# How the GpSimd queue waits for a routed unit's result before scattering it to DRAM

A Trainium2 kernel in raw Bass, reviewed for correctness before it was run.

## The reference

~~~python
import numpy as np
import jax
import jax.numpy as jnp
def _softmax(x, axis=-1):
    return jax.nn.softmax(x, axis=axis)
def _gelu(x):
    return jax.nn.gelu(x, approximate=True)
def _silu(x):
    return jax.nn.silu(x)
def _sigmoid(x):
    return jax.nn.sigmoid(x)
def _layernorm(x, axis=-1, eps=1e-05):
    m = jnp.mean(x, axis=axis, keepdims=True)
    v = jnp.var(x, axis=axis, keepdims=True)
    return (x - m) / jnp.sqrt(v + eps)
def _scatter_add(tgt, idx, src, axis=0):
    return tgt.at[idx].add(src)
def _segment_sum(src, seg, n):
    return jax.ops.segment_sum(src, seg, n)
kernel_name = 'mk_seq_postln_d1_jaxref_r8_65a276'
def setup_inputs(seed: int=0):
    np.random.seed(seed)
    _w = jnp.asarray
    def _L0_attn_setup():
        import jax, jax.numpy as jnp
        import numpy as np
        B_SZ, SEQ, D_MODEL = (2, 64, 128)
        EXPAND, HEAD_DIM = (2, 64)
        D_INNER = EXPAND * D_MODEL
        N_HEADS = D_INNER // HEAD_DIM
        D_STATE = 64
        EPS = 1e-06
        PROJ_DIM = 2 * D_INNER + 2 * N_HEADS * D_STATE + N_HEADS
        def _rope(x, theta):
            x0, x1 = (x[..., 0::2], x[..., 1::2])
            c, s = (jnp.cos(theta), jnp.sin(theta))
            y = jnp.stack([x0 * c - x1 * s, x0 * s + x1 * c], axis=-1)
            return y.reshape(x.shape)
        key = jax.random.key(seed)
        k = jax.random.split(key, 5)
        return {'hidden': jax.random.normal(k[0], (B_SZ, SEQ, D_MODEL), jnp.float32), 'W_in': 0.02 * jax.random.normal(k[1], (D_MODEL, PROJ_DIM), jnp.float32), 'dt_bias': 0.5 * jax.random.normal(k[2], (N_HEADS,), jnp.float32), 'A_log': 0.5 * jax.random.normal(k[3], (N_HEADS,), jnp.float32), 'norm_weight': jnp.ones((D_INNER,), jnp.float32), 'W_out': 0.02 * jax.random.normal(k[4], (D_INNER, D_MODEL), jnp.float32)}
    _L0_attn_in = _L0_attn_setup()
    def _L0_ffn_setup():
        import jax, jax.numpy as jnp
        import numpy as np
        D_MODEL = 128
        D_FF = 512
        N_EXP = 8
        TOP_K = 2
        def _gelu(x):
            return jax.nn.gelu(x, approximate=False)
        key = jax.random.key(seed)
        ks = jax.random.split(key, 12)
        s = 0.02
        return {'x': jax.random.normal(ks[0], (4, 256, D_MODEL), dtype=jnp.float32), 'shared_w1': jax.random.normal(ks[1], (D_MODEL, D_FF), dtype=jnp.float32) * s, 'shared_b1': jnp.zeros((D_FF,), jnp.float32), 'shared_w2': jax.random.normal(ks[2], (D_FF, D_MODEL), dtype=jnp.float32) * s, 'shared_b2': jnp.zeros((D_MODEL,), jnp.float32), 'router_w': jax.random.normal(ks[3], (D_MODEL, N_EXP), dtype=jnp.float32) * s, 'router_b': jnp.zeros((N_EXP,), jnp.float32), 'exp_w1': jax.random.normal(ks[4], (N_EXP, D_MODEL, D_FF), dtype=jnp.float32) * s, 'exp_b1': jnp.zeros((N_EXP, D_FF), jnp.float32), 'exp_w2': jax.random.normal(ks[5], (N_EXP, D_FF, D_MODEL), dtype=jnp.float32) * s, 'exp_b2': jnp.zeros((N_EXP, D_MODEL), jnp.float32)}
    _L0_ffn_in = _L0_ffn_setup()
    _d = {'L0_attn_hidden': _L0_attn_in['hidden'], 'L0_attn_W_in': _L0_attn_in['W_in'], 'L0_attn_dt_bias': _L0_attn_in['dt_bias'], 'L0_attn_A_log': _L0_attn_in['A_log'], 'L0_attn_norm_weight': _L0_attn_in['norm_weight'], 'L0_attn_W_out': _L0_attn_in['W_out'], 'L0_ffn_shared_w1': _L0_ffn_in['shared_w1'], 'L0_ffn_shared_b1': _L0_ffn_in['shared_b1'], 'L0_ffn_shared_w2': _L0_ffn_in['shared_w2'], 'L0_ffn_shared_b2': _L0_ffn_in['shared_b2'], 'L0_ffn_router_w': _L0_ffn_in['router_w'], 'L0_ffn_router_b': _L0_ffn_in['router_b'], 'L0_ffn_exp_w1': _L0_ffn_in['exp_w1'], 'L0_ffn_exp_b1': _L0_ffn_in['exp_b1'], 'L0_ffn_exp_w2': _L0_ffn_in['exp_w2'], 'L0_ffn_exp_b2': _L0_ffn_in['exp_b2']}
    _x0 = _d['L0_attn_hidden']
    _d['L0_attn_hidden'] = jax.random.normal(jax.random.fold_in(jax.random.key(seed), 1), (8, 256, 128), dtype=_x0.dtype)
    del _x0
    return _d
def reference(L0_attn_hidden, L0_attn_W_in, L0_attn_dt_bias, L0_attn_A_log, L0_attn_norm_weight, L0_attn_W_out, L0_ffn_shared_w1, L0_ffn_shared_b1, L0_ffn_shared_w2, L0_ffn_shared_b2, L0_ffn_router_w, L0_ffn_router_b, L0_ffn_exp_w1, L0_ffn_exp_b1, L0_ffn_exp_w2, L0_ffn_exp_b2):
    def _L0_attn_ref(hidden, W_in, dt_bias, A_log, norm_weight, W_out):
        import jax, jax.numpy as jnp
        import numpy as np
        B_SZ, SEQ, D_MODEL = (2, 64, 128)
        EXPAND, HEAD_DIM = (2, 64)
        D_INNER = EXPAND * D_MODEL
        N_HEADS = D_INNER // HEAD_DIM
        D_STATE = 64
        EPS = 1e-06
        PROJ_DIM = 2 * D_INNER + 2 * N_HEADS * D_STATE + N_HEADS
        def _rope(x, theta):
            x0, x1 = (x[..., 0::2], x[..., 1::2])
            c, s = (jnp.cos(theta), jnp.sin(theta))
            y = jnp.stack([x0 * c - x1 * s, x0 * s + x1 * c], axis=-1)
            return y.reshape(x.shape)
        b, l, _ = hidden.shape
        proj = hidden @ W_in
        hn = N_HEADS * D_STATE
        z = proj[..., :D_INNER]
        xr = proj[..., D_INNER:2 * D_INNER].reshape(b, l, N_HEADS, HEAD_DIM)
        Bm = proj[..., 2 * D_INNER:2 * D_INNER + hn].reshape(b, l, N_HEADS, D_STATE)
        Cm = proj[..., 2 * D_INNER + hn:2 * D_INNER + 2 * hn].reshape(b, l, N_HEADS, D_STATE)
        dt = jax.nn.softplus(proj[..., -N_HEADS:] + dt_bias)
        A = -jnp.exp(A_log)
        alpha = jnp.exp(dt * A)
        beta = 0.5 * dt * alpha
        gamma = 0.5 * dt
        half = D_STATE // 2
        inv_freq = 1.0 / 10000.0 ** (jnp.arange(half, dtype=jnp.float32) / half)
        theta = jnp.cumsum(dt, axis=1)[..., None] * inv_freq
        Bm = _rope(Bm, theta)
        Cm = _rope(Cm, theta)
        Bp = jnp.pad(Bm[:, :-1], ((0, 0), (1, 0), (0, 0), (0, 0)))
        xp = jnp.pad(xr[:, :-1], ((0, 0), (1, 0), (0, 0), (0, 0)))
        tl = lambda t: jnp.moveaxis(t, 1, 0)
        xs = (tl(xr), tl(Bm), tl(Cm), tl(Bp), tl(xp), tl(alpha), tl(beta), tl(gamma))
        h0 = jnp.zeros((b, N_HEADS, D_STATE, HEAD_DIM), hidden.dtype)
        def step(h, inp):
            x_t, B_t, C_t, Bprev, xprev, a, bt, g = inp
            h = a[..., None, None] * h + bt[..., None, None] * jnp.einsum('bhn,bhp->bhnp', Bprev, xprev) + g[..., None, None] * jnp.einsum('bhn,bhp->bhnp', B_t, x_t)
            y = jnp.einsum('bhn,bhnp->bhp', C_t, h)
            return (h, y)
        _, ys = jax.lax.scan(step, h0, xs)
        y = jnp.moveaxis(ys, 0, 1).reshape(b, l, D_INNER)
        y = y * jax.nn.silu(z)
        rms = jnp.sqrt(jnp.mean(y * y, axis=-1, keepdims=True) + EPS)
        y = y / rms * norm_weight
        return y @ W_out
    def _L0_ffn_ref(x, shared_w1, shared_b1, shared_w2, shared_b2, router_w, router_b, exp_w1, exp_b1, exp_w2, exp_b2):
        import jax, jax.numpy as jnp
        import numpy as np
        D_MODEL = 128
        D_FF = 512
        N_EXP = 8
        TOP_K = 2
        def _gelu(x):
            return jax.nn.gelu(x, approximate=False)
        leading = x.shape[:-1]
        d = x.shape[-1]
        xf = x.reshape(-1, d)
        T = xf.shape[0]
        h_shared = _gelu(xf @ shared_w1 + shared_b1) @ shared_w2 + shared_b2
        logits = xf @ router_w + router_b
        routing = jax.nn.softmax(logits, axis=-1)
        sel_w, sel_idx = jax.lax.top_k(routing, TOP_K)
        sel_w = sel_w / (jnp.sum(sel_w, axis=-1, keepdims=True) + 1e-09)
        combine = jnp.zeros((T, N_EXP), routing.dtype)
        combine = combine.at[jnp.arange(T)[:, None], sel_idx].add(sel_w)
        residual = jnp.zeros_like(xf)
        for e in range(N_EXP):
            h = _gelu(xf @ exp_w1[e] + exp_b1[e])
            y = h @ exp_w2[e] + exp_b2[e]
            residual = residual + combine[:, e:e + 1] * y
        out = h_shared + residual
        return out.reshape(*leading, d)
    x = L0_attn_hidden
    x = _layernorm(x + _L0_attn_ref(x, L0_attn_W_in, L0_attn_dt_bias, L0_attn_A_log, L0_attn_norm_weight, L0_attn_W_out), axis=-1)
    x = _layernorm(x + _L0_ffn_ref(x, L0_ffn_shared_w1, L0_ffn_shared_b1, L0_ffn_shared_w2, L0_ffn_shared_b2, L0_ffn_router_w, L0_ffn_router_b, L0_ffn_exp_w1, L0_ffn_exp_b1, L0_ffn_exp_w2, L0_ffn_exp_b2), axis=-1)
    return x
_drawn_inputs = setup_inputs
def setup_inputs(seed=0):
    import zlib
    import numpy as np
    out = dict(_drawn_inputs(seed))
    spreads = {'L0_attn_norm_weight': (1.0, 0.2),
     'L0_ffn_shared_b1': (0.0, 0.362),
     'L0_ffn_shared_b2': (0.0, 0.1),
     'L0_ffn_router_b': (0.0, 0.1),
     'L0_ffn_exp_b1': (0.0, 0.486),
     'L0_ffn_exp_b2': (0.0, 0.1)}
    factors = {}
    for name, (base, spread) in spreads.items():
        noise = np.random.default_rng([zlib.crc32(name.encode()), seed]).standard_normal(out[name].shape)
        drawn = base * np.exp(spread * noise) if base else spread * noise
        out[name] = jnp.asarray(drawn.astype(out[name].dtype))
    for name, factor in factors.items():
        out[name] = (out[name] * factor).astype(out[name].dtype)
    return out
~~~

## The kernel before

This version passed the check below.

Parts that the change does not touch are left out, as marked.

~~~python
from contextlib import ExitStack
import numpy as np
import concourse.bass as bass
from concourse import mybir
ALU = mybir.AluOpType
ACT = mybir.ActivationFunctionType
F32 = mybir.dt.float32
F16 = mybir.dt.float16
I32 = mybir.dt.int32
U32 = mybir.dt.uint32
AX_X = mybir.AxisListType.X
P = 128
NSEQ, L = 8, 256
T = NSEQ * L
NT = T // P
H, HD = 4, 64
HALF = 32
DI = H * HD
FF, NE = 512, 8
FC = FF // P
TS = 256
NR = 2 * T // TS + NE - 1
NS0 = 4
NU = NR + T // TS
LOOP0, LOOP1 = NS0 + 2, NS0 + (NR - 3) // 2 * 2
NSEL, NPOS = 15, 7
RW = P + 4
NROW = NE * T + TS
FILL = 10
CH = 512
NCH = T // CH
Z0, X0, B0, C0, DT0 = 0, DI, 2 * DI, 3 * DI, 4 * DI
RMS_EPS, LN_EPS = 1e-6, 1e-5
MAGIC = 12582912.0
TURN = 6.283185005187988
WS = 256.0
FAR = 1e30
def build(nc, hidden, w_in, w_dt, dt_bias, a_log, norm_w, w_out, inv_freq, w1, w2, b1, b2,
          router_w, router_b, xg, yk, out):
    ctx = ExitStack()
    with ctx:
        def sb(name, shape, dt=F32):
            return ctx.enter_context(nc.sbuf_tensor(name, shape, dt))
        def sem(name):
            return ctx.enter_context(nc.semaphore(name))
        hid = sb("hid", [P, NT, RW])
        rows = sb("rows", [P, 2, 2, RW])
        hidT = sb("hidT", [P, T])
        win = sb("win", [P, 4 * DI + H])
        wdt = sb("wdt", [P, P])
        wout = sb("wout", [P, 2, P])
        vecs = sb("vecs", [P, 16])
        half = sb("half", [P, 4])
        epsr = sb("epsr", [P, 2])
        epsl = sb("epsl", [P, 4])
        rw = sb("rw", [P, NE])
        rb = sb("rb", [P, NE])
        ident = sb("ident", [P, P])
        sel = sb("sel", [P, H, P])
        ones = sb("ones", [P, L])
        dt = sb("dt", [P, T])
        cum = sb("cum", [P, T])
        cosT = sb("cosT", [P, T])
        sinT = sb("sinT", [P, T])
        sc1 = sb("sc1", [P, T])
        sc2 = sb("sc2", [P, T])
        cumK = sb("cumK", [P, NT, H])
        dtK = sb("dtK", [P, NT, H])
        gK = sb("gK", [P, NT, H])
        gx = sb("gx", [P, NT, H])
        nratio = sb("nratio", [P, NT, H])
        hTb = sb("hTb", [P, L])
        th = sb("th", [P, 2, DI])
        szr = sb("szr", [P, 4, DI])
        xs = sb("xs", [P, 4, DI])
        U = sb("U", [P, 4, L])
        V = sb("V", [P, 4, L])
        R = sb("R", [P, 4, L])
        Bm = sb("Bm", [P, H, 2, L])
        D = sb("D", [P, H, 3, P])
        E = sb("E", [P, H, 3, P])
        DI0 = sb("DI0", [P, 2, H, P])
        Pm = sb("Pm", [P, H, 3, P])
        yg = sb("yg", [P, 2, DI])
        sq = sb("sq", [P, DI])
        ssq = sb("ssq", [P, 2])
        rms = sb("rms", [P, 2])
        yT = sb("yT", [P, 2, 2, P])
        x1p = sb("x1p", [P, 2, P])
        st = sb("st", [P, 2, 6])
        mv = sb("mv", [P, 2, 2])
        rstd = sb("rstd", [P, 2])
        x1 = sb("x1", [P, 2, P])
        x1Tb = sb("x1Tb", [P, L])
        x1h = sb("x1h", [P, T], F16)
        x1l = sb("x1l", [P, T], F16)
        LR = sb("LR", [P, 6 * NE])
        lg = sb("lg", [P, 2, NE])
        dS = sb("dS", [P, 2, NE])
        d2 = sb("d2", [P, 2, NE])
        q1 = sb("q1", [P, 2, NE])
        q2 = sb("q2", [P, 2, NE])
        q3 = sb("q3", [P, 2, NE])
        o12 = sb("o12", [P, 2, 2, NE])
        chosen = sb("chosen", [P, 2, NE])
        rr = sb("rr", [P, 4, 2])
        im8 = sb("im8", [P, 2, NE])
        below = sb("below", [P, P])
        cnt = sb("cnt", [P, 2, NE])
        part0 = sb("part0", [P, NE])
        pos = sb("pos", [P, 2, NE])
        pq = sb("pq", [P, 2, 2, NE])
        pf = sb("pf", [P, 4])
        posu = sb("posu", [P, 4], U32)
        dall = sb("dall", [P, NT, NE])
        r2all = sb("r2all", [P, NT])
        ex = sb("ex", [P, NT, NE])
        wk = sb("wk", [P, 8, NT])
        tb = sb("tb", [P, 6, NE])
        tg = sb("tg", [P, NR + 1, NE])
        tg2 = sb("tg2", [P, NR + 1, NE])
        tr = sb("tr", [P, 6, NR + 1])
        iotaR = sb("iotaR", [P, NR + 1, NE])
        tabs = sb("tabs", [P, 2, NR + 1], I32)
        w1r = sb("w1r", [P, 2, FF])
        w2r = sb("w2r", [P, 2, FC * P])
        b1a = sb("b1a", [P, NE + 1, FC])
        bcur = sb("bcur", [P, 2, FC])
        b2a = sb("b2a", [1, NE + 1, P])
        b2p = sb("b2p", [1, NE + 1, 2, P], F16)
        one16 = sb("one16", [1, P], F16)
        w2p = sb("w2p", [P, NE + 1, FC, 2, P], F16)
        ws1 = sb("ws1", [P, 2, FF], F16)
        xh = sb("xh", [P, 2, TS], F16)
        xl = sb("xl", [P, 2, TS], F16)
        idall = sb("idall", [P, NR, 2], U32)
        idc = sb("idc", [P, 2, 2], U32)
        fst = sb("fst", [P, 4, 6])
        fmv = sb("fmv", [P, 4, 2])
        frs = sb("frs", [P, 4])
        fnm = sb("fnm", [P, 4])
        wy2 = sb("wy2", [P, 4, P])
        w1h = sc1[:, :].bitcast(F16).rearrange("p (e f) -> p e f", f=FF)
        w1l = sc2[:, :].bitcast(F16).rearrange("p (e f) -> p e f", f=FF)
        g = dt[:, :].rearrange("p (r f) -> p r f", r=2)
        gh = U[:, :, :].rearrange("p a b -> p (a b)").bitcast(F16).rearrange("p (r f) -> p r f", r=2)
        gl = V[:, :, :].rearrange("p a b -> p (a b)").bitcast(F16).rearrange("p (r f) -> p r f", r=2)
        xt = cum[:, 0:4 * RW].rearrange("p (r s f) -> p r s f", r=2, s=2)
        yr = cum[:, 4 * RW:4 * RW + 512].rearrange("p (r s f) -> p r s f", r=2, s=2)
        tmp = cum[:, 4 * RW + 512:4 * RW + 1024].rearrange("p (r s f) -> p r s f", r=2, s=2)
        acc = hidT[:, :].rearrange("p (n f) -> p n f", f=P)
        ytk = [tab[:, q * 1024:(q + 1) * 1024].rearrange("p (n c f) -> p n c f", n=4, c=2)
               for tab in (cosT, sinT) for q in range(2)]
        filler = Pm[:, :, :, :].rearrange("p a b c -> p (a b c)")[:, 0:FILL * RW].rearrange("p (n f) -> p n f", f=RW)
        ps = ctx.enter_context(nc.psum_tensor("ps", [P, 8, 512], F32))
        Zb = ps[:, 0, :]
        BCb = ps[:, 1:3, :].rearrange("p a b -> p (a b)").rearrange("p (f t) -> p f t", t=L)
        S0b = ps[:, 3:5, :].rearrange("p a b -> p (a b)").rearrange("p (h t) -> p h t", t=L)
        S1b = ps[:, 5, :].rearrange("p (h t) -> p h t", t=P)
        Yb = ps[:, 6, :].rearrange("p (j f) -> p j f", j=2)
        Mb = ps[:, 7, :]
        Ob = [ps[:, 4 + q, :].rearrange("p (s l d) -> p s l d", s=2, l=2) for q in range(2)]
        dtb = ps[:, 4:8, :].rearrange("p a b -> p (a b)")
        s_hid = [sem(f"s_hid{q}") for q in range(4)]
        s_w = sem("s_w")
        s_vec = sem("s_vec")
        s_rw = sem("s_rw")
        s_cst = sem("s_cst")
        s_id = sem("s_id")
        s_hT = sem("s_hT")
        s_hTc = sem("s_hTc")
        s_dtp = sem("s_dtp")
        s_abs = sem("s_abs")
        s_A = sem("s_A")
        s_Aneg = sem("s_Aneg")
        s_wo = sem("s_wo")
        s_mx = sem("s_mx")
        s_dt = sem("s_dt")
        s_gs = sem("s_gs")
        s_cum = sem("s_cum")
        s_tab = sem("s_tab")
        s_absr = sem("s_absr")
        s_cos = sem("s_cos")
        s_sin = sem("s_sin")
        s_tk = sem("s_tk")
        s_tkc = sem("s_tkc")
        s_rat = sem("s_rat")
        s_hTb = sem("s_hTb")
        s_zx = sem("s_zx")
        s_th = sem("s_th")
        s_xs = sem("s_xs")
        s_sz = sem("s_sz")
        s_bc = sem("s_bc")
        s_uv = sem("s_uv")
        s_rope = sem("s_rope")
        s_bm = sem("s_bm")
        s_cb = sem("s_cb")
        s_D = sem("s_D")
        s_Dm = sem("s_Dm")
        s_di = sem("s_di")
        s_E = sem("s_E")
        s_Em = sem("s_Em")
        s_S = sem("s_S")
        s_P = sem("s_P")
        s_pv = sem("s_pv")
        s_yg = sem("s_yg")
        s_ssq = sem("s_ssq")
        s_rm = sem("s_rm")
        s_yT = sem("s_yT")
        s_yTc = sem("s_yTc")
        s_o = sem("s_o")
        s_x1p = sem("s_x1p")
        s_st = sem("s_st")
        s_mv = sem("s_mv")
        s_rstd = sem("s_rstd")
        s_x1 = sem("s_x1")
        s_x1T = sem("s_x1T")
        s_x1Tb = sem("s_x1Tb")
        s_x1h = sem("s_x1h")
        s_x1l = sem("s_x1l")
        s_lg = sem("s_lg")
        s_lgc = sem("s_lgc")
        s_b2 = sem("s_b2")
        s_fr = sem("s_fr")
        s_fill = sem("s_fill")
        s_xrow = sem("s_xrow")
        s_rows = sem("s_rows")
        s_row1 = sem("s_row1")
        s_sel = sem("s_sel")
        s_rk = sem("s_rk")
        s_pos = sem("s_pos")
        s_xg = sem("s_xg")
        s_tb = sem("s_tb")
        s_ex = sem("s_ex")
        s_wk = sem("s_wk")
        s_we = sem("s_we")
        s_wh = sem("s_wh")
        s_wl = sem("s_wl")
        s_xt = [sem(f"s_xt{q}") for q in range(2)]
        s_turn = sem("s_turn")
        s_bc1 = sem("s_bc1")
        s_xh = sem("s_xh")
        s_xl = sem("s_xl")
        s_ida = sem("s_ida")
        s_h = sem("s_h")
        s_g = sem("s_g")
        s_gh = sem("s_gh")
        s_gl = sem("s_gl")
        s_O = sem("s_O")
        s_ob = sem("s_ob")
        s_id2 = sem("s_id2")
        s_y = sem("s_y")
        s_yk = [sem(f"s_yk{q}") for q in range(2)]
        s_ax = sem("s_ax")
        s_ytk = [sem(f"s_ytk{q}") for q in range(NCH)]
        s_wy2 = sem("s_wy2")
        s_c = sem("s_c")
        s_fst = sem("s_fst")
        s_fmv = sem("s_fmv")
        s_frs = sem("s_frs")
        s_fnm = sem("s_fnm")
        s_fin = sem("s_fin")
        s_out = sem("s_out")
        block = ctx.enter_context(nc.Block())
        NVEC = 8
        @block.sync
        def _(sp):
            hv = hidden.rearrange("(n p) d -> p n d", p=P)
            for q in range(4):
                sp.dma_start(hid[:, 4 * q:4 * q + 4, 0:P], hv[:, 4 * q:4 * q + 4, :]).then_inc(s_hid[q], 16)
            def load_expert(e):
                if not isinstance(e, int) or e > 0:
                    sp.wait_ge(s_we, 32 * e)
                if not isinstance(e, int) or e > 1:
                    sp.wait_ge(s_wl, 2 * e - 2)
                slot = bass.ds(e % 2, 1)
                src1 = w1[bass.ds(e, 1)].rearrange("o p f -> p (o f)")
                src2 = w2[bass.ds(e, 1)].rearrange("o (c p) d -> p (o c) d", p=P)
                sp.dma_start(w1r[:, slot, :].rearrange("p o f -> p (o f)"), src1).then_inc(s_we, 16)
                sp.dma_start(w2r[:, slot, :].rearrange("p o (c d) -> p (o c) d", c=FC), src2).then_inc(s_we, 16)
            sp.wait_ge(s_fr, 2)
            xf = xg.rearrange("(q p n) f -> q p n f", p=P, n=FILL)
            for q in range(NROW // (P * FILL)):
                sp.dma_start(xf[q], filler).then_inc(s_fill, 16)
            load_expert(0)
            load_expert(1)
            with sp.Fori(2, NE + 1) as e:
                load_expert(e)
            def load_rows(r, par):
                row = sp.value_load(tabs[0:1, 1, bass.ds(r, 1)], min_val=0, max_val=NROW - TS)
                sp.dma_start(xt[:, par, :, :], xg[bass.ds(row, TS), :].rearrange("(p s) f -> p s f", s=2)).then_inc(s_xt[par], 16)
            sp.wait_ge(s_tb, 13)
            sp.wait_ge(s_xg, 64 * NSEQ)
            load_rows(0, 0)
            load_rows(1, 1)
            def reload_rows(r, par):
                sp.wait_ge(s_ida, r - 1)
                sp.wait_ge(s_turn, r - 1)
                load_rows(r, par)
            with sp.Fori(1, NR // 2) as k:
                reload_rows(2 * k, 0)
                reload_rows(2 * k + 1, 1)
            reload_rows(NR - 1, (NR - 1) % 2)
            ykv = yk.rearrange("(n p c) f -> p n c f", p=P, c=2)
            sp.wait_ge(s_yk[0], 32 * ((NR + 1) // 2))
            sp.wait_ge(s_yk[1], 32 * (NR // 2))
            for c in range(NCH):
                sp.dma_start(ytk[c], ykv[:, 4 * c:4 * c + 4]).then_inc(s_ytk[c], 16)
            ov = out.rearrange("(n p) d -> p n d", p=P)
            for c in range(NCH):
                sp.wait_ge(s_fin, 4 * (c + 1))
                sp.dma_start(ov[:, 4 * c:4 * c + 4, :], acc[:, 4 * c:4 * c + 4, :]).then_inc(s_out, 16)
            sp.wait_ge(s_out, 16 * NCH)
        @block.gpsimd
        def _(pool):
            gp = nc.gpsimd
            gp.memset(filler, 0.0).then_inc(s_fr, 1)
            pool.wait_ge(s_fr, 1)
            gp.memset(filler[:, :, P:RW], float(2 * T)).then_inc(s_fr, 1)
            gp.memset(ident[:, :], 0.0).then_inc(s_cst, 1)
            gp.memset(sel[:, :, :], 0.0).then_inc(s_cst, 1)
            pool.wait_ge(s_cst, 2)
            gp.affine_select(out=ident[:, :], in_=ident[:, :], compare_op=ALU.not_equal, fill=1.0,
                             base=0, pattern=[[-1, P]], channel_multiplier=1).then_inc(s_id, 1)
            gp.affine_select(out=sel[:, :, :], in_=sel[:, :, :], compare_op=ALU.not_equal, fill=1.0,
                             base=0, pattern=[[-HALF, H], [0, P]], channel_multiplier=1).then_inc(s_id, 1)
            gp.memset(ones[:, :], 1.0).then_inc(s_cst, 1)
            gp.memset(half[:, :], -0.5).then_inc(s_cst, 1)
            gp.memset(epsr[:, :], RMS_EPS).then_inc(s_cst, 1)
            gp.memset(epsl[:, :], LN_EPS).then_inc(s_cst, 1)
            gp.memset(Bm[:, :, :, :], 0.0).then_inc(s_cst, 1)
            gp.memset(below[:, :], 1.0).then_inc(s_cst, 1)
            pool.wait_ge(s_cst, 8)
            gp.affine_select(out=below[:, :], in_=below[:, :], compare_op=ALU.is_ge, fill=0.0,
                             base=-1, pattern=[[1, P]], channel_multiplier=-1).then_inc(s_cst, 1)
            gp.iota(im8[:, :, :], pattern=[[0, 2], [1, NE]], base=-NE, channel_multiplier=0,
                    allow_small_or_imprecise_dtypes=True).then_inc(s_cst, 1)
            gp.iota(part0[:, :], pattern=[[T, NE]], base=0, channel_multiplier=0,
                    allow_small_or_imprecise_dtypes=True).then_inc(s_cst, 1)
            gp.iota(cnt[:, 0, :], pattern=[[T, NE]], base=0, channel_multiplier=0,
                    allow_small_or_imprecise_dtypes=True).then_inc(s_cst, 1)
            gp.iota(iotaR[:, :, :], pattern=[[1, NR + 1], [0, NE]], base=0, channel_multiplier=0,
                    allow_small_or_imprecise_dtypes=True).then_inc(s_cst, 1)
            gp.iota(hid[:, :, P:RW], pattern=[[2 * P, NT], [0, RW - P]], base=0, channel_multiplier=2,
                    allow_small_or_imprecise_dtypes=True).then_inc(s_cst, 1)
            gp.memset(one16[:, :], 1.0).then_inc(s_cst, 1)
            pool.wait_ge(s_dt, 4)
            gp.tensor_copy(sc1[:, T - 1:T], dt[:, T - 1:T]).then_inc(s_gs, 1)
            gp.tensor_tensor(sc1[:, 0:T - 1], dt[:, 0:T - 1], dt[:, 1:T], ALU.add).then_inc(s_gs, 1)
            def rotate(b):
                pool.wait_ge(s_uv, 2 * b + 2)
                if not isinstance(b, int) or b > 0:
                    pool.wait_ge(s_S, b)
                    pool.wait_ge(s_bm, 4 * b)
                gp.tensor_tensor(R[:, 0::2, :], U[:, 0::2, :], V[:, 1::2, :], ALU.subtract).then_inc(s_rope, 1)
                gp.tensor_tensor(R[:, 1::2, :], V[:, 0::2, :], U[:, 1::2, :], ALU.add).then_inc(s_rope, 1)
            def distances(b):
                for j in range(2):
                    if j == 1:
                        pool.wait_ge(s_D, 2 * b + 2)
                    elif not isinstance(b, int) or b > 0:
                        pool.wait_ge(s_Em, 2 * b)
                    else:
                        pool.wait_ge(s_rat, 5)
                    gp.tensor_tensor(DI0[:, j, :, :], ident[:, :].rearrange("p (o t) -> p o t", o=1).broadcast_to([P, H, P]),
                                     nratio[:, bass.ds(2 * b + j, 1), :].rearrange("p o h -> p h o").broadcast_to([P, H, P]),
                                     ALU.mult).then_inc(s_di, 1)
                for j in range(2):
                    gp.affine_select(out=D[:, :, 2 * j, :], in_=D[:, :, 2 * j, :], compare_op=ALU.is_ge,
                                     fill=FAR, base=0, pattern=[[0, H], [1, P]],
                                     channel_multiplier=-1).then_inc(s_Dm, 1)
            def diagonal(b):
                pool.wait_ge(s_E, 4 * b + 4)
                pool.wait_ge(s_di, 2 * b + 2)
                for j in range(2):
                    gp.tensor_tensor(E[:, :, 2 * j, :], E[:, :, 2 * j, :], DI0[:, j, :, :],
                                     ALU.subtract).then_inc(s_Em, 1)
            def rms_rows(b):
                pool.wait_ge(s_ssq, 2 * b + 2)
                if not isinstance(b, int) or b > 0:
                    pool.wait_ge(s_x1p, 2 * b)
                gp.tensor_tensor(rms[:, :], ssq[:, :], epsr[:, :], ALU.add).then_inc(s_rm, 1)
                pool.wait_ge(s_rm, 2 * b + 1)
                gp.tensor_tensor(rms[:, :], rms[:, :], half[:, 0:2], ALU.pow).then_inc(s_rm, 1)
            def ln_rows(b):
                pool.wait_ge(s_mv, 2 * b + 2)
                if not isinstance(b, int) or b > 0:
                    pool.wait_ge(s_x1, 2 * b)
                gp.tensor_tensor(rstd[:, :], mv[:, :, 1], epsl[:, 0:2], ALU.add).then_inc(s_rstd, 1)
                pool.wait_ge(s_rstd, 2 * b + 1)
                gp.tensor_tensor(rstd[:, :], rstd[:, :], half[:, 0:2], ALU.pow).then_inc(s_rstd, 1)
            def low_part(b):
                pool.wait_ge(s_x1h, b + 1)
                gp.tensor_tensor(x1l[:, bass.ts(b, L)], x1Tb[:, :], x1h[:, bass.ts(b, L)], ALU.subtract).then_inc(s_x1l, 1)
            def wait_for_dma(signal, count):
                if not isinstance(count, int):
                    count = pool.snap(count)
                    pool.wait_ge(s_cst, 14)
                pool.wait_ge(signal, count)
            def route_rows(b):
                if isinstance(b, int) and b == 0:
                    pool.wait_ge(s_fill, 16 * (NROW // (P * FILL)))
                pool.wait_ge(s_rows, 2 * b + 2)
                pool.wait_ge(s_pos, NPOS * (b + 1))
                gp.tensor_tensor(rows[:, 1, :, P:RW], rows[:, 1, :, P:RW], ones[:, 0:2 * (RW - P)].rearrange("p (j f) -> p j f", j=2),
                                 ALU.add).then_inc(s_row1, 1)
                wait_for_dma(s_row1, b + 1)
                for c in range(2):
                    for j in range(2):
                        gp.indirect_dma_start(
                            out=xg, out_offset=bass.IndirectOffsetOnAxis(ap=posu[:, 2 * c + j:2 * c + j + 1], axis=0),
                            in_=rows[:, c, j, :], in_offset=None).then_inc(s_xg, 16)
            def step(k):
                if live(k, -1):
                    rms_rows(k - 1)
                if live(k, 1):
                    rotate(k + 1)
                    distances(k + 1)
                if live(k, -1):
                    ln_rows(k - 1)
                if live(k, 1):
                    diagonal(k + 1)
                if live(k, -1):
                    low_part(k - 1)
                if live(k, -3):
                    route_rows(k - 3)
            steps(pool, step)
            def unit(n, par):
                if routed(n):
                    r = n - NS0
                    wait_for_dma(s_y, n + 1)
                    for s in range(2):
                        gp.indirect_dma_start(
                            out=yk, out_offset=bass.IndirectOffsetOnAxis(ap=idc[:, par, s:s + 1], axis=0),
                            in_=yr[:, par, s, :], in_offset=None,
                            bounds_check=2 * T - 1, oob_is_err=False).then_inc(s_yk[par], 16)
                else:
                    i = shared_index(n)
                    pool.wait_ge(s_y, n + 1)
                    gp.tensor_tensor(acc[:, 2 * i:2 * i + 2, :], acc[:, 2 * i:2 * i + 2, :], hid[:, 2 * i:2 * i + 2, 0:P],
                                     ALU.add).then_inc(s_ax, 1)
            units(pool, unit)
            for c in range(NCH):
                pool.wait_ge(s_wk, 9)
                if c > 0:
                    pool.wait_ge(s_c, 5 * c)
                pool.wait_ge(s_ytk[c], 16)
                gp.tensor_tensor(wy2[:, :, :], ytk[c][:, :, 1, :],
                                 wk[:, 7, 4 * c:4 * c + 4].rearrange("p (n o) -> p n o", o=1).broadcast_to([P, 4, P]),
                                 ALU.mult).then_inc(s_wy2, 1)
                pool.wait_ge(s_fmv, 4 * c + 4)
                if c > 0:
                    pool.wait_ge(s_fin, 4 * c)
                gp.tensor_tensor(frs[:, :], fmv[:, :, 1], epsl[:, :], ALU.add).then_inc(s_frs, 1)
                pool.wait_ge(s_frs, 2 * c + 1)
                gp.tensor_tensor(frs[:, :], frs[:, :], half[:, :], ALU.pow).then_inc(s_frs, 1)
        @block.scalar
        def _(act):
            ac = nc.scalar
            act.dma_start(wdt[:, :], w_dt).then_inc(s_w, 16)
            act.dma_start(win[:, :], w_in).then_inc(s_w, 16)
            act.dma_start(vecs[:, 0:1], dt_bias).then_inc(s_vec, 16)
            act.dma_start(vecs[:, 1:2], inv_freq).then_inc(s_vec, 16)
            act.dma_start(vecs[:, 2:6], a_log).then_inc(s_vec, 16)
            act.dma_start(vecs[:, 6:8], norm_w).then_inc(s_vec, 16)
            act.dma_start(wout[:, :, :], w_out.rearrange("(c p) d -> p c d", p=P)).then_inc(s_vec, 16)
            act.dma_start(rw[:, :], router_w).then_inc(s_rw, 16)
            act.dma_start(rb[:, :], router_b).then_inc(s_rw, 16)
            act.dma_start(b1a[:, :, :], b1).then_inc(s_rw, 16)
            act.dma_start(b2a[:, :, :], b2).then_inc(s_rw, 16)
            act.wait_ge(s_vec, 80)
            ac.activation(vecs[:, 8:12], vecs[:, 2:6], ACT.Exp).then_inc(s_A, 1)
            act.wait_ge(s_dtp, 4)
            ac.activation(sc1[:, :], dtb, ACT.Abs, bias=vecs[:, 0:1]).then_inc(s_abs, 1)
            act.wait_ge(s_abs, 1)
            ac.activation(sc2[:, :], sc1[:, :], ACT.Exp, scale=-1.0).then_inc(s_abs, 1)
            act.wait_ge(s_abs, 2)
            for q in range(4):
                ac.activation(sc2[:, q * 512:(q + 1) * 512], sc2[:, q * 512:(q + 1) * 512], ACT.Ln,
                              bias=1.0).then_inc(s_abs, 1)
            act.wait_ge(s_tab, 3)
            ac.activation(sinT[:, :], sc2[:, :], ACT.Sin, scale=-TURN).then_inc(s_sin, 1)
            ac.activation(cosT[:, :], sc2[:, :], ACT.Abs).then_inc(s_absr, 1)
            act.wait_ge(s_absr, 1)
            act.wait_ge(s_Aneg, 2)
            ac.activation(cosT[:, :], cosT[:, :], ACT.Sin, scale=-TURN, bias=vecs[:, 12:13]).then_inc(s_cos, 1)
            def next_tile(b):
                if not isinstance(b, int) or b > 0:
                    act.wait_ge(s_zx, 2 * b)
                    act.wait_ge(s_bc, b)
                ac.copy(hTb[:, :], hidT[:, bass.ts(b, L)]).then_inc(s_hTb, 1)
            def gate(b, j):
                act.wait_ge(s_zx, 2 * b + j + 1)
                if not isinstance(b, int) or b > 0:
                    act.wait_ge(s_sz, 2 * b + j - 1)
                ac.activation(th[:, j, :], Zb[:, 0:DI], ACT.Tanh, scale=0.5).then_inc(s_th, 1)
            def mask(b):
                act.wait_ge(s_rope, 2 * b + 2)
                if not isinstance(b, int) or b > 0:
                    act.wait_ge(s_S, b)
                else:
                    act.wait_ge(s_cst, 7)
                for h in range(H):
                    rows = slice(HALF * h, HALF * h + HALF)
                    ac.copy(Bm[rows, h, :, :], R[rows, 0:2, :]).then_inc(s_bm, 1)
            def exponentials(b):
                act.wait_ge(s_Dm, 2 * b + 2)
                if not isinstance(b, int) or b > 0:
                    act.wait_ge(s_P, 2 * b)
                for h in range(H):
                    ac.activation(E[:, h, :, :], D[:, h, :, :], ACT.Exp, scale=vecs[:, 2 + h:3 + h]).then_inc(s_E, 1)
            def squares(b):
                act.wait_ge(s_yg, b + 1)
                if not isinstance(b, int) or b > 0:
                    act.wait_ge(s_rm, 2 * b)
                for j in range(2):
                    ac.activation(sq[:, :], yg[:, j, :], ACT.Square, scale=DI ** -0.5, accum_out=ssq[:, j:j + 1]).then_inc(s_ssq, 1)
                    act.wait_ge(s_ssq, 2 * b + j + 1)
            def copy_yT(b):
                act.wait_ge(s_yT, b + 1)
                ac.copy(yT[:, :, :, :].rearrange("p j c t -> p (j c t)"), Mb).then_inc(s_yTc, 1)
            def copy_x1T(b):
                act.wait_ge(s_x1T, b + 1)
                if not isinstance(b, int) or b > 0:
                    act.wait_ge(s_x1l, b)
                ac.copy(x1Tb[:, :], Mb[:, 0:L]).then_inc(s_x1Tb, 1)
                act.wait_ge(s_x1Tb, b + 1)
                ac.copy(x1h[:, bass.ts(b, L)], x1Tb[:, :]).then_inc(s_x1h, 1)
            def keep_rows(b):
                act.wait_ge(s_x1, 2 * b + 2)
                ac.copy(hid[:, bass.ds(2 * b, 2), 0:P], x1[:, :, :]).then_inc(s_xrow, 1)
            def lay_rows(b):
                act.wait_ge(s_xrow, b + 1)
                if isinstance(b, int) and b == 0:
                    act.wait_ge(s_cst, 14)
                else:
                    act.wait_ge(s_xg, 64 * b)
                for c in range(2):
                    ac.copy(rows[:, c, :, :], hid[:, bass.ds(2 * b, 2), :]).then_inc(s_rows, 1)
            def split_high(e):
                act.wait_ge(s_A, 1)
                act.wait_ge(s_we, 32 * e + 32)
                dst1 = ws1[:, 0, :] if is_shared(e) else w1h[:, bass.ds(e, 1), :].rearrange("p o f -> p (o f)")
                raw1 = w1r[:, bass.ds(e % 2, 1), :].rearrange("p o f -> p (o f)")
                raw2 = w2r[:, bass.ds(e % 2, 1), :].rearrange("p o (c d) -> p (o c) d", c=FC)
                ac.mul(dst1, raw1, WS).then_inc(s_wh, 1)
                ac.mul(w2p[:, bass.ds(e, 1), :, 0, :].rearrange("p o c d -> p (o c) d"), raw2, WS).then_inc(s_wh, 1)
            def step(k):
                if live(k, 1):
                    next_tile(k + 1)
                if live(k, -1):
                    squares(k - 1)
                    copy_yT(k - 1)
                if live(k, 1):
                    gate(k + 1, 0)
                    mask(k + 1)
                    gate(k + 1, 1)
                    exponentials(k + 1)
                if live(k, -1):
                    copy_x1T(k - 1)
                    keep_rows(k - 1)
                if live(k, -3):
                    lay_rows(k - 3)
                if live(k, 0) or k == NE:
                    split_high(k)
            act.wait_ge(s_tkc, 12)
            steps(act, step)
            act.wait_ge(s_sel, NSEL * NSEQ)
            ac.activation(ex[:, :, :], dall[:, :, :], ACT.Exp).then_inc(s_ex, 1)
            ac.activation(wk[:, 0, :], r2all[:, :], ACT.Exp).then_inc(s_ex, 1)
            def x_high(n, par):
                r = n - NS0
                if isinstance(r, int) and r == 0:
                    act.wait_ge(s_tb, 13)
                if not isinstance(r, int) or r > 1:
                    act.wait_ge(s_g, 4 * n - 4)
                e = act.value_load(tabs[0:1, 0, bass.ds(r, 1)], min_val=0, max_val=NE - 1)
                ac.copy(bcur[:, par, :], b1a[:, bass.ds(e, 1), :].rearrange("p o f -> p (o f)")).then_inc(s_bc1, 1)
                act.wait_ge(s_turn, r + 1)
                if not isinstance(r, int) or r > 1:
                    act.wait_ge(s_h, 2 * n - 2)
                ac.copy(xh[:, par, :], ps[:, 6 + par, 0:TS]).then_inc(s_xh, 1)
            def gelu(n, par):
                for f in range(FC):
                    if f == 0 and (not isinstance(n, int) or n > 1):
                        act.wait_ge(s_gl, 2 * n - 2)
                    if f == 0 and routed(n):
                        act.wait_ge(s_bc1, n - NS0 + 1)
                    if f % 2 == 0:
                        act.wait_ge(s_h, 2 * n + f // 2 + 1)
                    bias = bcur[:, par, f:f + 1] if routed(n) else b1a[:, NE, f:f + 1]
                    ac.activation(g[:, par, f * TS:(f + 1) * TS], ps[:, 2 * par + f // 2, (f % 2) * TS:(f % 2 + 1) * TS],
                                  ACT.Gelu, scale=1.0 / WS, bias=bias).then_inc(s_g, 1)
            def low_half(n, par):
                act.wait_ge(s_O, n + 1)
                if not isinstance(n, int) or n > 1:
                    act.wait_ge(s_y, n - 1)
                ac.mul(tmp[:, par, :, :], Ob[par][:, :, 1, :], 1.0 / WS).then_inc(s_ob, 1)
            gelu(0, 0)
# ... lines 600 to 613 left out
        def _(dve):
# ... lines 615 to 637 left out
            for b in range(NSEQ):
                dve.wait_ge(s_dt, b // 2 + 1)
                w = slice(b * L, (b + 1) * L)
                v.tensor_tensor_scan(cum[:, w], ones[:, :], dt[:, w], 0.0, ALU.mult, ALU.add).then_inc(s_cum, 1)
            dve.wait_ge(s_cum, NSEQ)
            v.tensor_scalar(sinT[:, :], cum[:, :], vecs[:, 1:2], float(1 / (2 * np.pi)), ALU.mult, ALU.mult).then_inc(s_tab, 1)
# ... lines 644 to 843 left out
            dve.wait_ge(s_tb, 4)
            v.tensor_tensor_scan(tb[:, 4, :], ones[:, 0:NE], tb[:, 3, :], 0.0, ALU.mult, ALU.add).then_inc(s_tb, 1)
            dve.wait_ge(s_tb, 5)
            m = NE - 1
# ... lines 848 to 896 left out
            def result(n, par):
# ... lines 898 to 908 left out
                v.scalar_tensor_tensor(out=dst, in0=Ob[par][:, :, 0, :], scalar=1.0 / WS, in1=tmp[:, par, :, :],
                                       op0=ALU.mult, op1=ALU.add).then_inc(s_y, 1)
            dve.wait_ge(s_rope, 2 * NSEQ)
            low(0, 0)
# ... lines 913 to 946 left out
        def _(pe):
# ... lines 948 to 1042 left out
            def rank(k):
# ... lines 1044 to 1048 left out
                pe.wait_ge(s_sel, NSEL * b + 13)
                for n, lhsT in enumerate((below[:, :], ones[:, 0:P])):
                    c0 = L + (2 + 2 * n) * NE
                    m = te.matmul(Mb[:, c0:c0 + 2 * NE], lhsT, chosen[:, :, :].rearrange("p j e -> p (j e)"), start=True, stop=True)
# ... lines 1053 to 1113 left out
            def second(n, par):
                if not isinstance(n, int) or n > 1:
                    pe.wait_ge(s_y, n - 1)
                e = expert(n) if routed(n) else NE
                w2e = w2p[:, bass.ds(e, 1), :, :, :].rearrange("p o c l d -> p (o c) (l d)")
# ... lines 1119 to 1167 left out
def kernel(**inputs):
# ... lines 1169 to 1175 left out
    arrays = {
# ... lines 1177 to 1183 left out
        "inv_freq": np.tile(inv, H).reshape(P, 1),
# ... lines 1185 to 1193 left out
    for name, x in arrays.items():
        x = np.ascontiguousarray(x)
        feed[f"in_{name}"] = x
        args.append(nc.dram_tensor(f"in_{name}", x.shape, mybir.dt.from_np(x.dtype), kind="ExternalInput").ap())
    xg = nc.dram_tensor("routed_rows", (NROW, RW), F32, kind="Internal").ap()
    yk = nc.dram_tensor("routed_results", (2 * T, P), F32, kind="Internal").ap()
    out = nc.dram_tensor("out_0", (T, P), F32, kind="ExternalOutput").ap()
# ... lines 1201 to 1204 left out
~~~

## The change

For each routed unit, GpSimd must see the finished tile in `yr` before its two indirect DMAs send the rows to `yk`. The wait on `s_y` is now given to a very small GpSimd multiply into a new tile, `carry`, and the DMAs follow that multiply in the queue. This replaces the snapped register count and the extra `s_cst` wait of `wait_for_dma` for these units, and leaves the scatter itself unchanged.

~~~diff
--- before.py
+++ after.py
@@ -138,8 +138,9 @@
         fst = sb("fst", [P, 4, 6])
         fmv = sb("fmv", [P, 4, 2])
         frs = sb("frs", [P, 4])
         fnm = sb("fnm", [P, 4])
+        carry = sb("carry", [P, 2])
         wy2 = sb("wy2", [P, 4, P])
         w1h = sc1[:, :].bitcast(F16).rearrange("p (e f) -> p e f", f=FF)
         w1l = sc2[:, :].bitcast(F16).rearrange("p (e f) -> p e f", f=FF)
         g = dt[:, :].rearrange("p (r f) -> p r f", r=2)
@@ -427,9 +428,10 @@
             steps(pool, step)
             def unit(n, par):
                 if routed(n):
                     r = n - NS0
-                    wait_for_dma(s_y, n + 1)
+                    pool.wait_ge(s_y, n + 1)
+                    gp.tensor_tensor(carry[:, :], ones[:, 0:2], ones[:, 0:2], ALU.mult)
                     for s in range(2):
                         gp.indirect_dma_start(
                             out=yk, out_offset=bass.IndirectOffsetOnAxis(ap=idc[:, par, s:s + 1], axis=0),
                             in_=yr[:, par, s, :], in_offset=None,
~~~

## The check

The check is the build for the chip, then a run in the instruction-level simulator with its race detector on. The run must end, and the outputs must be finite and agree with the reference within bounds. The ways it can end:

A. it passes
B. a data race: two accesses to the same memory (SBUF, PSUM or DRAM) that nothing orders, a PSUM bank conflict among them
C. a semaphore race: a wait that different increments can meet, or an increment or clear that is not ordered with a wait and can change what the wait sees
D. deadlock or hang: instructions wait on each other for ever, whether the build finds the cycle, the simulator stops, or the run times out
E. NaN or inf turns up in an output or on the way
F. wrong values: finite, but they differ from the reference by more than the check allows
G. a read of memory that was never written or still holds another tile's data, or an access out of bounds
H. the build refuses the kernel: no space, an operand or instruction that the hardware rules do not allow, or a check of the builder such as low-precision accumulation
I. the chip stops the program with an error

## The review, before the run

**What changed.** The routed branch of `unit` no longer calls `wait_for_dma(s_y, n + 1)`. It now runs `pool.wait_ge(s_y, n + 1)`, then `gp.tensor_tensor(carry[:, :], ones[:, 0:2], ones[:, 0:2], ALU.mult)`, then the same two indirect DMAs.

**`yr` and `idc` into the scatter.** The vector engine writes `yr` and increments `s_y` once per unit. GpSimd waits for `n + 1` earlier in the same queue than both DMAs, with the same count as before. This holds if a wait taken by the multiply also holds back the DMAs behind it, which is likely on a queue taken in order. It is a second, smaller doubt.

**`s_yk`.** The increments are unchanged: two DMAs of 16 per unit. With `NR` = 23 there are 12 units of one parity and 11 of the other. That meets `32 * ((NR + 1) // 2)` = 384 and `32 * (NR // 2)` = 352. No wait lost its increment, so there is no new deadlock.

**Dropped `s_cst` wait.** The 14 increments cover the constants up to the iota on `hid`. `wait_for_dma` in `route_rows` keeps its own wait, and `lay_rows` waits on the scalar engine. `ones` is the third `s_cst` increment, and GpSimd has already passed `pool.wait_ge(s_cst, 8)`. The read of `ones[:, 0:2]` is written and ordered.

**Space, shape, dtype.** `carry` is `[P, 2]` in F32, or 8 bytes per partition. Summing the visible allocations gives roughly 195 KiB per partition against about 208 KiB usable. Both inputs are `[P, 2]` F32 in SBUF. A register count waited on before a GpSimd `tensor_tensor` already occurs at `pool.wait_ge(s_rm, 2 * b + 1)`, so this form builds.

**Values.** `carry` is always 1 × 1 = 1 and nothing reads it. It cannot disturb the output or introduce NaN.

**`carry` written again: the least trusted place.** There is one `carry` tile with no parity index, and the multiply has no `.then_inc`. Routed units are n = 4 to 26 (`NS0` = 4, `NR` = 23), so 23 writes hit the same bytes. Between the write of unit 4 and that of unit 5, GpSimd runs two indirect DMAs and waits for `s_y` ≥ 6.

That `s_y` increment comes from the vector engine, which never learns that unit 4's multiply finished. The DMAs signal `s_yk`, which gates a later reuse of `yr`, not the next unit. No chain of semaphores leads from one write of `carry` to the next. Only program order on GpSimd stands between them.

The Trainium skill's "GPSIMD Engine Reference" says completion gates only what waits on the instruction's semaphore; it does not hold back the next Pool instruction. On the chip each core rewrites its own partitions with the same value, so the result is harmless. A detector that requires completion to be observed still sees two unordered writes.

Outside TensorE, the existing code consistently treats same-engine hazards as needing a semaphore:
- `gp.memset(filler, 0.0)` is followed by `pool.wait_ge(s_fr, 1)` before the second memset over part of it, which is write after write on GpSimd.
- `squares` has `act.wait_ge(s_ssq, 2 * b + j + 1)` between two activations that share only the junk output `sq`.
- `distances` waits on GpSimd's own `s_Em` before rewriting `DI0`, which only GpSimd reads.
- `x_high` waits for `s_g` ≥ `4 * n - 4`, the scalar engine's own count, before rewriting `bcur`.

The new write is the only visible repeated one without such cover. A `.then_inc` on the multiply and a wait for its previous count would close the gap. The remaining hope for a pass is that the detector treats two writes by one engine as ordered by the queue.

**Chances.** A 0.21, B 0.70, C 0.02, D 0.02, E 0.005, F 0.01, G 0.01, H 0.02, I 0.005.

Forecast: B

## The result

The version failed with a data race.

~~~text
RaceCondition: Single-core race (core 0)
WRITE(carry) without proper synchronization with prior op WRITE(carry) which is Pool instruction #175, but this WRITE is only synchronized with Pool instructions through #166.
Prior Instruction I-551 :  PL TensorTensor wait:S[s_y]>=5 out=[dt.float32@carry_set:[[2, 128], [1, 2]]] in=[dt.float32@ones_set:[[256, 128], [1, 2]], dt.float32@ones_set:[[256, 128], [1, 2]]] op=AluOpType.mult 
Current Instruction I-559 :  PL TensorTensor wait:S[s_y]>=6 out=[dt.float32@carry_set:[[2, 128], [1, 2]]] in=[dt.float32@ones_set:[[256, 128], [1, 2]], dt.float32@ones_set:[[256, 128], [1, 2]]] op=AluOpType.mult 
~~~

## The repair

A later version passed the same check. Against the failing version:

~~~diff
--- before.py
+++ after.py
@@ -247,18 +247,19 @@
         s_g = sem("s_g")
         s_gh = sem("s_gh")
         s_gl = sem("s_gl")
         s_O = sem("s_O")
         s_ob = sem("s_ob")
         s_id2 = sem("s_id2")
         s_y = sem("s_y")
         s_yk = [sem(f"s_yk{q}") for q in range(2)]
         s_ax = sem("s_ax")
+        s_carry = sem("s_carry")
         s_ytk = [sem(f"s_ytk{q}") for q in range(NCH)]
         s_wy2 = sem("s_wy2")
         s_c = sem("s_c")
         s_fst = sem("s_fst")
         s_fmv = sem("s_fmv")
         s_frs = sem("s_frs")
         s_fnm = sem("s_fnm")
         s_fin = sem("s_fin")
         s_out = sem("s_out")
@@ -424,19 +425,21 @@
                 if live(k, -1):
                     low_part(k - 1)
                 if live(k, -3):
                     route_rows(k - 3)
             steps(pool, step)
             def unit(n, par):
                 if routed(n):
                     r = n - NS0
                     pool.wait_ge(s_y, n + 1)
-                    gp.tensor_tensor(carry[:, :], ones[:, 0:2], ones[:, 0:2], ALU.mult)
+                    if not isinstance(r, int) or r > 0:
+                        pool.wait_ge(s_carry, r)
+                    gp.tensor_tensor(carry[:, :], ones[:, 0:2], ones[:, 0:2], ALU.mult).then_inc(s_carry, 1)
                     for s in range(2):
                         gp.indirect_dma_start(
                             out=yk, out_offset=bass.IndirectOffsetOnAxis(ap=idc[:, par, s:s + 1], axis=0),
                             in_=yr[:, par, s, :], in_offset=None,
                             bounds_check=2 * T - 1, oob_is_err=False).then_inc(s_yk[par], 16)
                 else:
                     i = shared_index(n)
                     pool.wait_ge(s_y, n + 1)
                     gp.tensor_tensor(acc[:, 2 * i:2 * i + 2, :], acc[:, 2 * i:2 * i + 2, :], hid[:, 2 * i:2 * i + 2, 0:P],
~~~

## Which parts matter

Each of these was run through the same check:

- only the part of the repair at lines 256 to 256 (from `s_ytk = [sem(f"s_ytk{q}") for q in range(NCH)]`) of the failing version: failed with a data race, as before

## Why

**The fault.** In the routed branch of `unit`, the failing version has these two lines:

`pool.wait_ge(s_y, n + 1)`
`gp.tensor_tensor(carry[:, :], ones[:, 0:2], ones[:, 0:2], ALU.mult)`

There is one `carry` tile of shape `[P, 2]`, with no parity index, so every routed unit writes the same bytes. The multiply has no `.then_inc`. No semaphore wait on any engine, GpSimd itself included, can therefore be directly for its completion.

**How the message arises.** The prior instruction waits for `s_y` ≥ 5, so n + 1 = 5, n = 4, and r = n - `NS0` = 0. The current instruction waits for `s_y` ≥ 6, so n = 5 and r = 1. These are the first two routed units. Both names in the message are `carry`, and both accesses are writes on the Pool queue.

Before the second multiply, the queue's only new wait is on `s_y`. That semaphore is raised by the vector engine's `scalar_tensor_tensor(...).then_inc(s_y, 1)`. The increment says that unit 5's result is in `yr`, and it carries no news that unit 4's multiply has finished. The two indirect DMAs between the multiplies signal `s_yk`, not the completion of the multiply. The checker puts this in numbers: the earlier write is Pool instruction #175, and the second write is synchronised with Pool only through #166.

So program order on the Pool queue did not count as order between these two writes for this checker. The same gap exists before each later routed unit. `NR` = 2·2048/256 + 8 - 1 = 23, which gives 23 writes and 22 neighbouring pairs. The run stopped at the first pair.

**The repair.** The multiply gains `.then_inc(s_carry, 1)`. For r > 0, `pool.wait_ge(s_carry, r)` now stands before it. When unit r is reached, r earlier multiplies have been queued, one per unit from 0 to r - 1. The count r is therefore met exactly when all of them have completed. At r = 1 the wait needs 1, which unit 0's multiply supplies. At r = 0 there is no earlier write, and the test skips the wait. A register-valued r also takes the wait, because `not isinstance(r, int)` is true.

The declaration `s_carry = sem("s_carry")` orders nothing. The run with that part alone failed with the same kind of race. It is needed only so that the other lines have a semaphore to name. The increment and the wait make the order together. Neither was run without the other.

**Cure or silence.** The repair creates a real order between the writes, so it removes what the checker reported. It changes no value: the product is always 1 × 1 = 1, and no shown line reads `carry`. A second way would be to restore `wait_for_dma(s_y, n + 1)` and drop the multiply. That is the branch of the earlier version, which passed.

**Not settled.** The message does not show which instruction #166 is. No run shows whether, for a register-valued `n`, a plain `pool.wait_ge(s_y, n + 1)` directly before the DMAs, with no multiply, would pass (not run). Nor does any run show whether a separate `carry` slot per unit would pass (not run).

## On a chip

Probably no harm on a chip: by the Trainium skill's "GPSIMD Engine Reference", consecutive Pool instructions are not a barrier between cores, but each core serves its own 16 partitions, so each core only rewrites its own bytes. By the code, every write stores the same 1 and no shown line reads `carry`, so only the checker objects here; no chip run is shown.

## The review in hindsight

The forecast was right, and so was the place: "`carry` written again: the least trusted place". The deciding step was to take the reused tile, list its writes, and look for a semaphore chain from one write to the next. It found that "the multiply has no `.then_inc`" and that the `s_y` increment "comes from the vector engine, which never learns that unit 4's multiply finished". The message names that very pair, with waits on `s_y` of 5 and 6.

The second useful step was to look for signs of the checker's rule in code that had passed. The two memsets of `filler` with `pool.wait_ge(s_fr, 1)` between them are a GpSimd write after write with a wait on its own semaphore. The two activations that share `sq` show the same on the scalar engine. This weighed against the main hope for a pass, that queue order on one engine might be enough, though code that passes with a wait does not show that the wait was needed; the message settled it for Pool.

The proposed remedy, an increment on the multiply and a wait for the previous count, is what the repair did. The review left open whether a wait taken by the multiply also holds back the DMAs. The failing run raised no complaint about `yr` before it stopped, and the repaired version passed, though with a further wait in front of the multiply.

## What to carry to other kernels

When a change adds a scratch write inside a loop, treat the scratch tile as a buffer with a reuse hazard, even if nothing reads it and the value never changes. Look for a semaphore raised by the previous write and waited on before the next. Order in one engine's queue did not satisfy this race detector, and a wait on another engine's progress does not help unless that engine has observed the earlier write. Declaring a semaphore orders nothing; the increment and the wait on it must both be in place with matching counts.
